# A change to a kernel

A Trainium2 kernel in raw Bass. Each change is traced through the code before it is run; then its result is given, and at the end why.

## The inputs

From the reference program:

~~~python
kernel_name = 'mk_metaformer_d1_conv_nhwc256_8ee2c2'
~~~

The reference program's inputs, by name, type and shape:

~~~text
x: float32 [4, 48, 48, 256]
L0_conv_sin: float32 [48, 48, 32]
L0_conv_cos: float32 [48, 48, 32]
L0_conv_mask: float32 [8, 2304, 2304]
L0_conv_Wq: float32 [256, 256]
L0_conv_bq: float32 [256]
L0_conv_Wk: float32 [256, 256]
L0_conv_bk: float32 [256]
L0_conv_Wv: float32 [256, 256]
L0_conv_bv: float32 [256]
L0_conv_dw_w: float32 [5, 5, 1, 256]
L0_conv_dw_b: float32 [256]
L0_conv_Wo: float32 [256, 256]
L0_conv_bo: float32 [256]
L0_ffn_W_gat: float32 [256, 16]
L0_ffn_att_src: float32 [4, 4]
L0_ffn_att_dst: float32 [4, 4]
L0_ffn_b_gat: float32 [16]
L0_ffn_ln_gamma: float32 [16]
L0_ffn_ln_beta: float32 [16]
L0_ffn_W1: float32 [4, 256, 512]
L0_ffn_b1: float32 [4, 512]
L0_ffn_W2: float32 [4, 512, 256]
L0_ffn_b2: float32 [4, 256]
L0_ffn_edge_index: int32 [2, 1048576]
~~~

## The kernel

This version passes the check below. Parts that the changes do not touch are left out, as marked.

~~~python
from contextlib import ExitStack
import numpy as np
import concourse.bass as bass
from concourse import mybir
F32 = mybir.dt.float32
F16 = mybir.dt.float16
BF16 = mybir.dt.bfloat16
I32 = mybir.dt.int32
I16 = mybir.dt.int16
U32 = mybir.dt.uint32
ALU = mybir.AluOpType
ACT = mybir.ActivationFunctionType
AX = mybir.AxisListType
REDUCE_MAX = bass.bass_isa.ReduceOp.max
B, H, W, C = 4, 48, 48, 256
NH, HD = 8, 32
N = H * W
M = B * N
P = 128
CC = C // P
TG = 3
GT = TG * P
GI = N // GT
NG = M // GT
GR = GT // W
PH, PW = H + 4, W + 4
VS = 3 * HD
# ... lines 28 to 30 left out
NX, GF, GHD = 4, 512, 4
HF = GHD * NX
TR = HF + GHD
E = 1048576
EC = E // P
ET = 16
# ... lines 37 to 40 left out
FT = FG * P
# ... lines 42 to 47 left out
class Steps:
    def __init__(self, eng, sem, start=0):
        self.eng, self.sem, self.start, self.n = eng, sem, start, 0
    def __call__(self, ins, lag=0):
        self.mark(ins)
        if self.n > lag:
            self.eng.wait_ge(self.sem, self.start + self.n - lag)
# ... lines 55 to 57 left out
    def wait(self):
        self.eng.wait_ge(self.sem, self.start + self.n)
# ... lines 60 to 62 left out
    def sb(self, name, shape, dt=F32):
        return self.ctx.enter_context(self.nc.sbuf_tensor(f"{self.tag}_{name}", shape, dt))
    def ps(self, name, shape, dt=F32):
        return self.ctx.enter_context(self.nc.psum_tensor(f"{self.tag}_{name}", shape, dt))
    def sem(self, name):
        return self.ctx.enter_context(self.nc.semaphore(f"{self.tag}_{name}"))
def make_identity(pool, ident, sem):
    pool.memset(ident[:, :], 0.0).then_inc(sem, 1)
# ... lines 71 to 73 left out
def part_wait(eng, passed):
    eng.sem_inc(passed, 1)
# ... lines 76 to 89 left out
def project_and_pack(nc, a, scr):
    BITS = EC.bit_length() - 1
    ctx = ExitStack()
    with ctx:
# ... lines 94 to 100 left out
        ident = s.sb("ident", [P, P])
# ... lines 102 to 105 left out
        cos = s.sb("cos", [P, N])
        sin = s.sb("sin", [P, N])
# ... lines 108 to 112 left out
        hi = [[s.sb(f"hi{i}{j}", [P, CC, GT], F16) for j in range(2)] for i in range(2)]
        lo = [[s.sb(f"lo{i}{j}", [P, CC, GT], F16) for j in range(2)] for i in range(2)]
        v_chan = [s.sb(f"v_chan{i}", [P, CC, GT]) for i in range(2)]
        v_tok = s.sb("v_tok", [P, TG, C])
        v_stack = [s.sb(f"v_stack{i}", [P, TG, NH, VS], F16) for i in range(2)]
# ... lines 118 to 122 left out
        before = s.sb("before", [P, EC], I16)
# ... lines 124 to 140 left out
        turn_done = s.sem("turn_done")
# ... lines 142 to 146 left out
        hi_ok = s.sem("hi_ok")
# ... lines 148 to 153 left out
        stored = [s.sem(f"stored{i}") for i in range(2)]
# ... lines 155 to 169 left out
        def _(sp):
            for par in range(2):
                sp.sem_inc(stored[par], 16)
            for i, n in enumerate(["Wq", "Wq_swap", "Wk", "Wk_swap", "Wv"]):
                sp.dma_start(w[i][:, :, :], a[n].rearrange("(k p) n -> p k n", p=P)).then_inc(const_in, 16)
            for i, n in enumerate(["bq", "bq_swap", "bk", "bk_swap", "bv"]):
                sp.dma_start(bias[:, i, :], a[n]).then_inc(const_in, 16)
            sp.dma_start(bv_row[:, :], a["bv_row"].to_broadcast([P, C])).then_inc(const_in, 16)
            for r in range(P // HD):
                sp.dma_start(cos[r * HD:(r + 1) * HD, :], a["cos"]).then_inc(const_in, 16)
                sp.dma_start(sin[r * HD:(r + 1) * HD, :], a["sin"]).then_inc(const_in, 16)
# ... lines 181 to 184 left out
            for b in range(B):
                sp.dma_start(scr["v_pad"].rearrange("(m p) b n -> b p m n", p=P)[b],
                             zeros[:, None, :].to_broadcast([P, CC, PH * PW])).then_inc(zeroed, 16)
            sp.wait_ge(zeroed, 1 + 16 * B)
            sp.wait_ge(ident_ok, 4)
            with sp.Fori(0, B) as b:
                with sp.Fori(0, GI // 2) as gp:
                    for par in range(2):
                        g = b * GI + gp * 2 + par
                        tok = g * GT
                        for i, name in enumerate(["q_parts", "k_parts"]):
                            dst = scr[name].rearrange("(m h) (s d) n -> s m h d n", m=CC, d=HD)
                            sp.wait_ge(parts_ok, 2 * g + i + 1)
                            for sl, part in enumerate([hi, hi, lo, lo] if i == 0 else [hi, lo, hi, lo]):
                                for m in range(CC):
                                    sp.dma_start(dst[sl, m, :, :, bass.ds(tok, GT)], part[i][par][:, m, :])\
                                        .then_inc(stored[par], 16)
                        sp.wait_ge(v_ok, g + 1)
                        dst = scr["v_pad"].rearrange("(m p) b (r w) -> m p b r w", p=P, w=PW)
                        for m in range(CC):
                            sp.dma_start(dst[m, :, b, bass.ds(gp * 2 * GR + par * GR + 2, GR), 2:2 + W],
                                           v_chan[par][:, m, :].rearrange("p (r w) -> p r w", w=W))\
                                .then_inc(stored[par], 16)
                        dst = scr["v_stack"].rearrange("b h p (g k) -> b g p h k", k=TG * VS)
                        for t in range(TG):
                            sp.dma_start(dst[b, gp * 2 + par, :, :, t * VS:(t + 1) * VS],
                                           v_stack[par][:, t, :, :]).then_inc(stored[par], 16)
            for par in range(2):
                sp.wait_ge(stored[par], 16 + 16 * STORES * NG // 2)
# ... lines 214 to 219 left out
        def _(pool):
            make_identity(pool, ident, ident_ok)
            for i in range(2):
                pool.memset(v_stack[i][:, :, :, 2 * HD:], 1.0).then_inc(ident_ok, 1)
            with pool.Fori(0, NG // 2) as i:
# ... lines 225 to 232 left out
        def _(pe):
# ... lines 234 to 237 left out
            with pe.Fori(0, NG // 2) as i:
                for par in range(2):
# ... lines 240 to 242 left out
                    for t in range(TG):
                        for m in range(CC):
                            last = pe.transpose(t_ps[:, m, t * P:(t + 1) * P], x_norm[par][:, t, m * P:(m + 1) * P],
                                                ident[:, :])
                    last.then_inc(turn_done, 1)
                    pe.wait_ge(turn_done, g + 1)
                    pe.sem_inc(norm_free, 1)
                    pe.wait_ge(xT_ok, 2 + 2 * g + 2)
                    for n in range(12):
# ... lines 252 to 256 left out
                        if n < 10:
                            wi, m = (n % 4, n // 4) if n < 8 else (4, n - 8)
                            for k in range(CC):
                                last = pe.matmul(o_ps[:, bank, :GT], w[wi][:, k, m * P:(m + 1) * P], xT[:, k, :],
                                                 start=(k == 0), stop=(k == CC - 1))
                        else:
                            for t in ([0, 1] if n == 10 else [2]):
                                for k in range(CC):
                                    last = pe.matmul(o_ps[:, bank, (t % 2) * C:(t % 2 + 1) * C],
                                                     xT[:, k, t * P:(t + 1) * P], w[4][:, k, :],
                                                     start=(k == 0), stop=(k == CC - 1))
                        last.then_inc(lin_done, 1)
        @block.scalar
        def _(act):
# ... lines 271 to 273 left out
            act.mul(bias[:, 2:4, :], bias[:, 2:4, :], HD ** -0.5).then_inc(act_const, 1)
# ... lines 275 to 277 left out
            with act.Fori(0, NG // 2) as i:
                for par in range(2):
# ... lines 280 to 282 left out
                    act.wait_ge(turn_done, g + 1)
                    for m in range(CC):
                        if m == 0:
                            act.wait_ge(lin_done, 12 + 12 * g)
                        act.activation(xT[:, m, :], t_ps[:, m, :GT], ACT.Identity).then_inc(xT_ok, 1)
                    for n in range(8):
# ... lines 289 to 292 left out
                        act.activation(lin[:, wi, m, :], o_ps[:, wi, :GT], ACT.Identity, bias=bias[:, wi, m:m + 1],
                                       scale=1.0 if wi < 2 else HD ** -0.5).then_inc(lin_taken, 1)
                    act.wait_ge(stored[par], 16 + 16 * STORES * i)
                    for m in range(CC):
                        act.wait_ge(lin_done, 12 + 12 * g + 9 + m)
                        act.activation(v_chan[par][:, m, :], o_ps[:, 4 + m, :GT], ACT.Identity,
                                       bias=bias[:, 4, m:m + 1]).then_inc(v_rows_taken, 1)
                    for n in range(2):
                        act.wait_ge(turned_ok, 2 * g + n + 1)
                        act.activation(hi[n][par][:, :, :], turned[n][:, :, :], ACT.Identity).then_inc(hi_ok, 1)
                    act.wait_ge(v_tok_ok, g + 1)
                    act.activation(v_stack[par][:, :, :, 0:HD], v_tok[:, :, :].rearrange("p t (h d) -> p t h d", d=HD),
                                   ACT.Identity, scale=V_SCALE).then_inc(v_hi_ok, 1)
        @block.vector
        def _(dve):
# ... lines 308 to 316 left out
            def normalise(g, i, par, started):
# ... lines 318 to 324 left out
                for t in range(TG):
                    last = dve.tensor_scalar(x_norm[par][:, t, :], x_in[par][:, t, :], mean_var[:, t, 0:1],
                                             rstd[:, t:t + 1], ALU.subtract, ALU.mult)
                last.then_inc(norm_ok, 1)
# ... lines 329 to 331 left out
            def edge_keys():
                dve.wait_ge(edge_in, 32)
                pack(dve.tensor_scalar(dropped[:, :], key[:, :], float(M), None, ALU.is_ge))
                pack(dve.tensor_tensor_scan(before[:, :], dropped[:, :], dropped[:, :], 0.0, ALU.add, ALU.max))
# ... lines 336 to 338 left out
                dve.tensor_scalar(kept[:, :], before[:, EC - 1:EC], -1.0, float(EC), ALU.mult, ALU.add).then_inc(kept_ok, 1)
# ... lines 340 to 351 left out
            for g in range(NG):
# ... lines 353 to 361 left out
                here = bass.ds(g % GI * GT, GT)
                dve.wait_ge(stored[par], 16 + 16 * STORES * i)
                for n in range(2):
# ... lines 365 to 368 left out
                                           cos[:, None, here].to_broadcast([P, CC, GT]), ALU.mult))
                    dve.tensor_tensor(turned[n][:, :, :], turned[n][:, :, :], tmp[:, :, :],
                                      ALU.add).then_inc(turned_ok, 1)
                    dve.wait_ge(turned_ok, 2 * g + n + 1)
                    dve.sem_inc(lin_free, 1)
                dve.wait_ge(lin_done, 12 + 12 * g + 12)
                dve.tensor_tensor(v_tok[:, 0:2, :], o_ps[:, 4, :].rearrange("p (t c) -> p t c", t=2),
                                  bv_row[:, None, :].to_broadcast([P, 2, C]), ALU.add).then_inc(v_rows_taken, 1)
                dve.tensor_tensor(v_tok[:, 2, :], o_ps[:, 5, 0:C], bv_row[:, :], ALU.add)\
                    .then_inc(v_rows_taken, 1)
                dve.wait_ge(v_rows_taken, 4 * g + 8)
                dve.sem_inc(v_tok_ok, 1)
                for n in range(2):
                    dve.wait_ge(hi_ok, 2 * g + n + 1)
                    dve.tensor_tensor(lo[n][par][:, :, :], turned[n][:, :, :], hi[n][par][:, :, :],
                                      ALU.subtract).then_inc(parts_ok, 1)
                dve.wait_ge(parts_ok, 2 * g + 2)
                dve.wait_ge(v_hi_ok, g + 1)
                for t in range(TG):
                    step(dve.scalar_tensor_tensor(
                        out=v_stack[par][:, t, :, HD:2 * HD],
                        in0=v_tok[:, t, :].rearrange("p (h d) -> p h d", d=HD), scalar=V_SCALE,
                        in1=v_stack[par][:, t, :, 0:HD], op0=ALU.mult, op1=ALU.subtract))
                dve.sem_inc(v_ok, 1)
            move(NG // 2 - 1)
            for bit in range(NG // 2, BITS):
                find_movers(bit)
                move(bit)
            pack(dve.memset(tail[:, :], 0))
            dve.wait_ge(most_ok, 1)
# ... lines 399 to 407 stand in the diff
    T_RING, PART_RING = 3, 6
    ctx = ExitStack()
    with ctx:
        s = Space(nc, ctx, "att")
        q_sb = [s.sb(f"q{b}", [P, GT], F16) for b in range(B)]
        k_sb = [s.sb(f"k{b}", [P, N], F16) for b in range(B)]
        v_sb = [s.sb(f"v{b}", [P, JM, VS], F16) for b in range(B)]
        mask = [s.sb(f"mask{t}", [P, N]) for t in range(TG)]
        prob = [s.sb(f"prob{i}", [P, TG, N]) for i in range(2)]
        row_max = [s.sb(f"row_max{i}", [P, TG, 3]) for i in range(2)]
# ... lines 418 to 425 stand in the diff
        turn_ps = [s.ps(f"turn{i}", [P, 512]) for i in range(T_RING)]
        out_ps = s.ps("out_ps", [P, 512])
        ident_ok = s.sem("ident_ok")
        q_in = [s.sem(f"q_in{b}") for b in range(B)]
        k_in = [s.sem(f"k_in{b}") for b in range(B)]
        v_in = [s.sem(f"v_in{b}") for b in range(B)]
        mask_in = [s.sem(f"mask_in{t}") for t in range(TG)]
        score_done = s.sem("score_done")
        score_taken = s.sem("score_taken")
        max_ok = s.sem("max_ok")
        exp_ok = s.sem("exp_ok")
# ... lines 437 to 447 stand in the diff
            for b in range(B):
                if b == 3:
                    for t in range(TG):
                        if not first:
                            sp.wait_ge(score_taken, 2 + SPI * it - UC + 3 * t + 3)
                        sp.dma_start(mask[t][:, :], a["mask"].rearrange("h (g t p) m -> h g t p m", t=TG, p=P)[h, g, t])\
                            .then_inc(mask_in[t], 16)
                if not first:
                    sp.wait_ge(score_done, SPI * it - SPI + UC * b + UC)
                sp.dma_start(q_sb[b][:, :], scr["q_parts"][h, :, bass.ds(g * GT + b * N, GT)]).then_inc(q_in[b], 16)
                if new_head:
                    sp.dma_start(k_sb[b][:, :], scr["k_parts"][h, :, b * N:(b + 1) * N]).then_inc(k_in[b], 16)
            if new_head:
                for b in range(B):
                    if not first:
                        sp.wait_ge(av_done, PART_RING + JPI * it - JPI + JPU * (b + 1))
                    sp.dma_start(v_sb[b][:, :, :], scr["v_stack"][b, h].rearrange("p (j v) -> p j v", v=VS))\
                        .then_inc(v_in[b], 16)
        @block.sync
        def _(sp):
            loads(sp, 0, 0, True, True)
            with sp.Fori(1, GI) as g:
                loads(sp, 0, g, False, False)
            with sp.Fori(1, NH) as h:
                loads(sp, h, 0, True, False)
                with sp.Fori(1, GI) as g:
                    loads(sp, h, g, False, False)
# ... lines 475 to 491 stand in the diff
            static = isinstance(it, int)
            for k in ks:
                b, c = k // UC, k % UC
                if not (static and it >= ITER):
                    t, part = c // 3, c % 3
                    if c == 0:
                        pe.wait_ge(q_in[b], it * 16 + 16)
                        pe.wait_ge(k_in[b], h * 16 + 16)
                    pe.wait_ge(score_taken, it * SPI + k + 1)
                    for c0, n in ((0, 512), (512, KC - 512)):
                        last = pe.matmul(score_ps[k % 2][:, c0:c0 + n], q_sb[b][:, t * P:(t + 1) * P],
                                         k_sb[b][:, part * KC + c0:part * KC + c0 + n], start=True, stop=True)
                    last.then_inc(score_done, 1)
                for jj in range(2):
                    j = 2 * (k - TURN_LAG) + jj
                    if not (static and not 0 <= it * JPI + j < ITER * JPI):
# ... lines 508 to 514 stand in the diff
                        last.then_inc(turn_done, 1)
                    j -= AV_LAG
                    if not (static and not 0 <= it * JPI + j < ITER * JPI):
                        ab, aj = j // JPU % B, j % JPU
# ... lines 519 to 528 stand in the diff
        def _(pe):
            pe.sem_inc(turn_done, 2 * JPU)
            pe.sem_inc(av_done, PART_RING)
            pe.wait_ge(ident_ok, 2)
            pe_steps(pe, 0, 0, True, 0, range(SPI))
            with pe.Fori(1, GI) as g:
                pe_steps(pe, 0, g, False, g, range(SPI))
            with pe.Fori(1, NH) as h:
                pe_steps(pe, h, 0, True, h * GI, range(SPI))
                with pe.Fori(1, GI) as g:
                    pe_steps(pe, h, g, False, h * GI + g, range(SPI))
            pe_steps(pe, NH, 0, True, ITER, DRAIN)
        def act_steps(act, it, ks):
            static = isinstance(it, int)
            for k in ks:
                e = k - EXP_LAG
                if not (static and not 0 <= it * SPI + e < ITER * SPI):
                    b, c = e // UC % B, e % UC
                    t, part = c // 3, c % 3
                    if part == 0:
                        act.wait_ge(max_ok, it * B * TG + e // 3 + 1)
                    span = prob[b % 2][:, t, part * KC:(part + 1) * KC]
                    act.activation(span, span, ACT.Exp, bias=neg_max[b % 2][:, t:t + 1]).then_inc(exp_ok, 1)
                for jj in range(2):
                    j = 2 * (k - TURN_LAG) + jj
                    if not (static and not 0 <= it * JPI + j < ITER * JPI + AV_LAG):
                        tj = j % JPU
# ... lines 556 to 562 stand in the diff
                            ub = u % B
                            act.wait_ge(av_done, PART_RING + it * JPI + (u + 1) * JPU)
                            act.wait_ge(stored[ub % 2], 48 * (it * 2 + u // 2))
                            act.activation(out_sb[ub % 2][:, :], out_ps[:VS, :GT], ACT.Identity).then_inc(evac_ok, 1)
        @block.scalar
        def _(act):
            act_steps(act, 0, range(SPI))
            with act.Fori(1, ITER) as it:
                act_steps(act, it, range(SPI))
            act_steps(act, ITER, DRAIN)
        def dve_steps(dve, it, ks):
            static = isinstance(it, int)
            for k in ks:
                b, c = k // UC, k % UC
                if not (static and it >= ITER):
                    t, part = c // 3, c % 3
                    if b == 0 and part == 0:
                        dve.wait_ge(mask_in[t], it * 16 + 16)
                    dve.wait_ge(score_done, it * SPI + k + 1)
                    dve.wait_ge(turn_done, it * JPI + b * JPU + (part + 1) * JPU // 3)
                    part_wait(dve, passed)
                    dve.tensor_tensor_reduce(out=prob[b % 2][:, t, part * KC:(part + 1) * KC],
                                             in0=score_ps[k % 2][:, :KC], in1=mask[t][:, part * KC:(part + 1) * KC],
                                             scale=1.0, scalar=-3e38, op0=ALU.add, op1=ALU.max,
                                             accum_out=row_max[b % 2][:, t, part:part + 1]).then_inc(score_taken, 1)
                    if part == 2:
                        dve.wait_ge(score_taken, 2 + it * SPI + k + 1)
                        part_wait(dve, passed)
                        dve.tensor_tensor_reduce(out=junk[:, :], in0=row_max[b % 2][:, t, :], in1=shift[:, :],
                                                 scale=-1.0, scalar=3e38, op0=ALU.add, op1=ALU.min,
# ... lines 593 to 599 stand in the diff
                                          hi[tj % PART_RING][:, :], ALU.subtract).then_inc(lo_ok, 1)
# ... lines 601 to 607 stand in the diff
            with dve.Fori(1, ITER) as it:
                dve_steps(dve, it, range(SPI))
            dve_steps(dve, ITER, DRAIN)
def mix_and_normalise(nc, a, scr):
    TAPS = 25
    PE_TAPS = list(range(13, TAPS))
    DVE_TAPS = list(range(13))
    WIN = (GR + 4) * PW
    NP = len(PE_TAPS)
    ctx = ExitStack()
    with ctx:
        s = Space(nc, ctx, "mix")
        att = [s.sb(f"att{i}", [P, 3, CC, GT]) for i in range(2)]
        denom = s.sb("denom", [P, NH * M // P])
        win = [s.sb(f"win{i}", [P, CC, WIN]) for i in range(2)]
        x_res = [s.sb(f"x_res{i}", [P, TG, C]) for i in range(2)]
        acc = s.sb("acc", [P, CC, GT])
        yT = [s.sb(f"yT{i}", [P, CC, GT]) for i in range(2)]
        x2 = [s.sb(f"x2{i}", [P, TG, C]) for i in range(2)]
        x_norm = s.sb("x_norm", [P, TG, C])
        tT = [s.sb(f"tT{i}", [P, CC, GT]) for i in range(2)]
        node = [s.sb(f"node{i}", [P, TG, HF + 2 * GHD]) for i in range(2)]
        prod = s.sb("prod", [P, 2, TG, HF])
        stats = s.sb("stats", [P, TG, 6])
        mean_var = s.sb("mean_var", [P, TG, 2])
        rstd = s.sb("rstd", [P, TG])
        newton = s.sb("newton", [P, TG])
        eps = s.sb("eps", [P, 1])
        ident = s.sb("ident", [P, P])
        diag = s.sb("diag", [P, CC, NP, P])
# ... lines 638 to 664 left out
        turn_done = s.sem("turn_done")
# ... lines 666 to 668 left out
        stored = [s.sem(f"stored{i}") for i in range(2)]
# ... lines 670 to 678 left out
        def _(sp):
# ... lines 680 to 687 left out
            sp.dma_start(denom[:, :], scr["att_sum"].rearrange("h (q n) -> (h q) n", q=P // NH)).then_inc(denom_in, 16)
# ... lines 689 to 691 left out
            def load(b, gi, g, par):
                for k in range(2):
                    sp.dma_start(att[par][:, k, :, :],
                                 scr["att"].rearrange("k (m p) n -> k p m n", p=P)[k, :, :, bass.ds(g * GT, GT)])\
                        .then_inc(in_ready[par], 16)
                for m in range(CC):
                    sp.dma_start(att[par][:, 2, m, :],
                                 scr["denom"].rearrange("(m h) n -> m h n", m=CC)[m, :, None, bass.ds(g * GT, GT)]
                                 .to_broadcast([P // HD, HD, GT])).then_inc(in_ready[par], 16)
                sp.dma_start(win[par][:, :, :],
                             scr["v_pad"].rearrange("(m p) b n -> b p m n", p=P)[b, :, :, bass.ds(gi * (GR * PW), WIN)])\
                    .then_inc(in_ready[par], 16)
            with sp.Fori(0, B) as b:
                with sp.Fori(0, GI // 2) as gp:
                    for par in range(2):
                        sp.wait_ge(in_free, b * GI + gp * 2 + par + 1)
                        load(b, gp * 2 + par, b * GI + gp * 2 + par, par)
# ... lines 709 to 711 left out
        def _(pool):
            make_identity(pool, ident, ident_ok)
            pool.wait_ge(const_in, 16 * NCONST)
            with pool.Fori(0, NG // 2) as i:
                for par in range(2):
# ... lines 717 to 720 left out
                    pool.tensor_tensor(x_res[par][:, :, :], x_res[par][:, :, :],
                                       bo_row[:, None, :].to_broadcast([P, TG, C]), ALU.add).then_inc(x_res_ok, 1)
        def pairs(eng, step, last):
            for par in range(2):
                step(par, 0, par, par == 0)
            with eng.Fori(1, NG // 2) as i:
                for par in range(2):
                    step(2 * i + par, i, par, False)
            last()
        @block.scalar
        def _(act):
            def turn(g, i, par):
                act.wait_ge(turn_done, g + 1)
                for m in range(CC):
                    act.activation(tT[par][:, m, :], t_ps[:, m, :GT], ACT.Identity).then_inc(tT_ok, 1)
                act.wait_ge(tT_ok, 2 * g + 2)
                act.dma_start(tT_v[:, :, bass.ds(g * GT, GT)], tT[par][:, :, :]).then_inc(stored[par], 16)
                act.wait_ge(node_ok, g + 1)
                act.dma_start(node_v[g], node[par][:, :, :]).then_inc(stored[par], 16)
            def one(g, i, par, first):
                act.wait_ge(x2_ok, g + 1)
                act.dma_start(x2_v[g], x2[par][:, :, :]).then_inc(stored[par], 16)
# ... lines 743 to 747 left out
            for par in range(2):
                act.wait_ge(stored[par], 48 * NG // 2)
        @block.tensor
        def _(pe):
            def conv(g, i, par):
                pe.wait_ge(in_ready[par], 80 * i + 80)
                for m in range(CC):
                    view = win[par][:, m, :].rearrange("p (r w) -> p r w", w=PW)
                    for n, q in enumerate(PE_TAPS):
                        last = pe.matmul(conv_ps[m][:, :GT], diag[:, m, n, :],
                                         view[:, q // 5:q // 5 + GR, q % 5:q % 5 + W],
                                         start=(n == 0), stop=(n == NP - 1))
                last.then_inc(conv_done, 1)
            def turn(g, par):
                pe.wait_ge(norm_ok, g + 1)
                for t in range(TG):
                    for m in range(CC):
                        last = pe.transpose(t_ps[:, m, t * P:(t + 1) * P], x_norm[:, t, m * P:(m + 1) * P], ident[:, :])
                last.then_inc(turn_done, 1)
                pe.wait_ge(tT_ok, 2 * g + 2)
                for t in range(TG):
                    for k in range(CC):
                        last = pe.matmul(h_ps[:, t, :], tT[par][:, k, t * P:(t + 1) * P], w_gat[:, k, :],
                                         start=(k == 0), stop=(k == CC - 1))
                last.then_inc(h_done, 1)
            def one(g, i, par, first):
# ... lines 774 to 776 left out
                for t in range(TG):
                    for k in range(CC):
                        last = pe.matmul(o_ps[:, t, :], yT[par][:, k, t * P:(t + 1) * P], wo[:, k, :],
                                         start=(k == 0), stop=(k == CC - 1))
                last.then_inc(o_done, 1)
# ... lines 782 to 789 left out
        def _(dve):
# ... lines 791 to 798 left out
            for m in range(CC):
                for n, q in enumerate(PE_TAPS):
                    last = dve.tensor_scalar(diag[:, m, n, :], ident[:, :], taps[:, m, q:q + 1], None, ALU.mult)
            last.then_inc(const_ok, 1)
            def mix(g, i, par):
                dve.wait_ge(in_ready[par], 80 * i + 80)
                step(dve.tensor_tensor(att[par][:, 0, :, :], att[par][:, 0, :, :], att[par][:, 1, :, :], ALU.add))
                step(dve.scalar_tensor_tensor(out=acc[:, :, :], in0=att[par][:, 0, :, :], scalar=1.0 / V_SCALE,
                                              in1=att[par][:, 2, :, :], op0=ALU.mult, op1=ALU.mult))
                for q in DVE_TAPS:
                    for m in range(CC):
                        view = win[par][:, m, :].rearrange("p (r w) -> p r w", w=PW)
                        sums = acc[:, m, :].rearrange("p (r w) -> p r w", w=W)
                        step(dve.scalar_tensor_tensor(out=sums, in0=view[:, q // 5:q // 5 + GR, q % 5:q % 5 + W],
                                                      scalar=taps[:, m, q:q + 1], in1=sums,
                                                      op0=ALU.mult, op1=ALU.add), lag=1)
                step.wait()
                dve.wait_ge(conv_done, g + 1)
                for m in range(CC):
                    dve.scalar_tensor_tensor(out=yT[par][:, m, :], in0=conv_ps[m][:, :GT], scalar=dw_b[:, m:m + 1],
                                             in1=acc[:, m, :], op0=ALU.add, op1=ALU.add).then_inc(yT_ok, 1)
                dve.wait_ge(yT_ok, 2 * g + 2)
                dve.sem_inc(in_free, 1)
            def features(g, par):
# ... lines 823 to 827 left out
                for k in range(2):
                    last = dve.tensor_reduce(node[par][:, :, HF + k * GHD:HF + (k + 1) * GHD],
                                             prod[:, k, :, :].rearrange("p t (h x) -> p t h x", x=NX), AX.X, ALU.add)
                last.then_inc(node_ok, 1)
# ... lines 832 to 835 left out
            def one(g, i, par, first):
# ... lines 837 to 839 left out
                if not (isinstance(i, int) and i == 0):
                    dve.wait_ge(stored[par], 48 * i)
                dve.tensor_tensor(x2[par][:, :, :], o_ps[:, 0:TG, :], x_res[par][:, :, :], ALU.add).then_inc(x2_ok, 1)
# ... lines 843 to 851 left out
                for t in range(TG):
                    last = dve.tensor_scalar(x_norm[:, t, :], x2[par][:, t, :], mean_var[:, t, 0:1],
                                             rstd[:, t:t + 1], ALU.subtract, ALU.mult)
                last.then_inc(norm_ok, 1)
# ... lines 856 to 860 left out
def aggregate(nc, a, scr):
# ... lines 862 to 866 left out
    AROWS = LO * TR
# ... lines 868 to 871 left out
    with ctx:
# ... lines 873 to 885 left out
        lo = s.sb("lo", [P, ET])
        hi = s.sb("hi", [P, ET])
# ... lines 888 to 893 left out
        part = [s.sb(f"part{i}", [P, ET, TR], F16) for i in range(3)]
        one_lo = s.sb("one_lo", [P, ET, LO], F16)
        spread = [[s.sb(f"spread{i}{k}", [P, ET, LO, TR], F16) for k in range(3)] for i in range(2)]
        one_hi = [s.sb(f"one_hi{i}", [P, HI], F16) for i in range(B_RING)]
        iota_i = s.sb("iota_i", [P, HI], I32)
        iota_hi = s.sb("iota_hi", [P, HI], F16)
# ... lines 900 to 910 left out
        ident = s.sb("ident", [P, P])
# ... lines 912 to 955 left out
        evac_ok = s.sem("evac_ok")
# ... lines 957 to 962 left out
        stored = s.sem("stored")
        block = ctx.enter_context(nc.Block())
        def edge_loop(eng, body, group=None):
# ... lines 966 to 978 left out
        def by_range(eng, loop):
            eng.wait_ge(wide_ok, 1)
# ... lines 981 to 986 left out
        def _(sp):
            sp.dma_start(counts[:, :], scr["counts"]).then_inc(const_in, 16)
            sp.dma_start(nodes[:, :, :], scr["nodes"].rearrange("(t p) f -> p t f", p=P)).then_inc(const_in, 16)
            for dst, n in ((b_gat, "b_gat"), (gamma, "ln_gamma"), (beta, "ln_beta")):
                sp.dma_start(dst[:, :], a[n].to_broadcast([P, HF])).then_inc(const_in, 16)
# ... lines 992 to 1030 left out
            sp.dma_start(scr["gates"].rearrange("(t p) f -> p t f", p=P), gates[:, :, :]).then_inc(stored, 16)
            sp.wait_ge(stored, 16)
# ... lines 1033 to 1083 left out
        def _(pe):
# ... lines 1085 to 1092 left out
            def hide(g, e):
                if e == 0:
                    pe.wait_ge(t_in, 16 * g + 16)
                for c in range(FC):
                    for k in range(CC):
                        last = pe.matmul(h_ps[:, c, :FT], w1[:, k, e, c * P:(c + 1) * P], tT[:, k, :],
                                         start=(k == 0), stop=(k == CC - 1))
                    last.then_inc(h_done, 1)
            def output(g, e):
                pe.wait_ge(gelu_ok, (g * NX + e) * FC + FC)
                pe.wait_ge(y_taken, g * NX + e + 1)
                for t in range(FG):
                    for c in range(FC):
                        last = pe.matmul(y_ps[:, t, :], hidden[:, c, t * P:(t + 1) * P], w2[:, e, c, :],
                                         start=(c == 0), stop=(c == FC - 1))
                last.then_inc(y_done, 1)
# ... lines 1109 to 1112 left out
            def edges(parts, dt):
                def body(c, with_group):
                    for par in range(2):
                        pe.wait_ge(spread_ok, 2 * c + par + 1)
                        for t in range(ET):
                            pe.wait_ge(one_ok, (2 * c + par) * ET + t + 1)
                            for k in range(parts):
                                weights = spread[par][k][:, t, :, :].rearrange("p l f -> p (l f)")
                                for n in range(3):
                                    last = pe.matmul(acc[:AROWS, n, :], weights.bitcast(dt),
                                                     one_hi[t % B_RING][:, n * 512:(n + 1) * 512].bitcast(dt),
                                                     start=False, stop=False, skip_group_check=True)
                            last.then_inc(tile_done, 1)
# ... lines 1126 to 1131 left out
            for n in range(3):
                last = pe.matmul(acc[:AROWS, n, :], zeros[:, 0:AROWS], zeros[:, :], start=False, stop=True,
                                 skip_group_check=True)
            last.then_inc(acc_done, 1)
            pe.wait_ge(evac_ok, 1)
# ... lines 1137 to 1143 left out
        def _(dve):
# ... lines 1145 to 1203 left out
            def take_output(g, e):
                dve.wait_ge(y_stored[e % 2], 16 + 16 * (g * (NX // 2) + e // 2))
                dve.wait_ge(y_done, 1 + g * NX + e + 1)
                dve.tensor_tensor(y[e % 2][:, :, :], y_ps[:, :, :],
                                  b2_row[:, e, None, :].to_broadcast([P, FG, C]), ALU.add).then_inc(y_taken, 1)
            def process(n, i, par, parts, dt, g):
# ... lines 1210 to 1224 left out
                whole = val
                for k in range(parts - 1):
                    step(dve.tensor_copy(pieces[k], whole[:, :, :]))
                    last = k == parts - 2
                    step(dve.tensor_tensor(pieces[k + 1] if last else rest[:, :, :], whole[:, :, :], pieces[k],
                                           ALU.subtract))
                    whole = rest
# ... lines 1232 to 1265 left out
            dve.tensor_copy(acc_sb[:, :].rearrange("p (n c) -> p n c", n=3), acc[:AROWS, :, :]).then_inc(evac_ok, 1)
# ... lines 1267 to 1312 left out
def combine(nc, scr, out):
    RING = 4
    ctx = ExitStack()
    with ctx:
# ... lines 1317 to 1323 left out
        stored = [s.sem(f"stored{i}") for i in range(RING)]
# ... lines 1325 to 1330 left out
        def _(sp):
            sp.dma_start(gates[:, :, :], scr["gates"].rearrange("(t p) f -> p t f", p=P)).then_inc(gates_in, 16)
            for r in range(RING):
                sp.sem_inc(stored[r], 16)
            with sp.Fori(0, NFG // RING) as i:
                for r in range(RING):
                    sp.wait_ge(stored[r], 16 + 16 * i)
# ... lines 1338 to 1340 left out
        def _(act):
            with act.Fori(0, NFG // RING) as i:
                for r in range(RING):
                    act.wait_ge(total_ok, i * RING + r + 1)
                    act.dma_start(out_v[i * RING + r], total[r][:, :, :]).then_inc(stored[r], 16)
            for r in range(RING):
                act.wait_ge(stored[r], 16 + 16 * NFG // RING)
# ... lines 1348 to 1389 left out
def metaformer(nc, a, out):
# ... lines 1391 to 1398 left out
    scr = {n: nc.dram_tensor(f"scr_{n}", shape, dt, kind="Internal").ap() for n, (shape, dt) in shapes.items()}
# ... lines 1400 to 1417 left out
~~~

## The check

Each version is built for the chip and then run in the instruction-level simulator with its race detector on. The run must end, and the outputs must be finite and agree with the reference within bounds. A version can fail by a data race, a semaphore race, a deadlock, NaN or inf, wrong values, a read of memory that it has not written, or a refusal by the build. The simulator fills memory that was never written with NaN and refuses most reads of bytes that still belong to an earlier tile.

## Change 1, to the kernel above

~~~diff
--- before.py
+++ after.py
@@ -399,9 +399,10 @@
             pack(dve.tensor_copy(count[:, 0:1], most[:, :]))
             dve.tensor_copy(count[:, 1:2], kept[:, :]).then_inc(packed, 1)
 def attend(nc, a, scr):
+    WHOLE = (4, 10, 16)
     UC = 9
     KC = N // 3
-    EXP_LAG, TURN_LAG, AV_LAG = 3, 12, 3
+    EXP_LAG, TURN_LAG, AV_LAG = 3, 13, 3
     SPI = B * UC
     JPU, JPI = JM, B * JM
     ITER = NH * GI
@@ -418,8 +419,11 @@
         neg_max = [s.sb(f"neg_max{i}", [P, TG]) for i in range(2)]
         shift = s.sb("shift", [P, 3])
         junk = s.sb("junk", [P, 3])
-        hi = [s.sb(f"hi{i}", [P, GT], F16) for i in range(PART_RING)]
-        lo = [s.sb(f"lo{i}", [P, GT], F16) for i in range(PART_RING)]
+        pair = [s.sb(f"pair{i}", [P, 2 * GT], F16) for i in range(PART_RING)]
+        hi = [p[:, 0:GT] for p in pair]
+        lo = [p[:, GT:] for p in pair]
+        whole = [p[:, :].bitcast(F32) for p in pair]
+        v_whole = [s.sb(f"v_whole{b}", [P, len(WHOLE), VS]) for b in range(B)]
         out_sb = [s.sb(f"out{i}", [VS, GT]) for i in range(2)]
         ident = s.sb("ident", [P, P])
         score_ps = [s.ps(f"score{i}", [P, 1024]) for i in range(2)]
@@ -437,11 +441,19 @@
         turn_done = s.sem("turn_done")
         hi_ok = s.sem("hi_ok")
         lo_ok = s.sem("lo_ok")
+        v_whole_ok = s.sem("v_whole_ok")
         av_done = s.sem("av_done")
         evac_ok = s.sem("evac_ok")
         stored = [s.sem(f"stored{i}") for i in range(2)]
         shift_ok = s.sem("shift_ok")
         passed = s.sem("passed")
+        def splits(j):
+            return j // JPU * (JPU - len(WHOLE)) + sum(1 for k in range(j % JPU) if k not in WHOLE)
+        def wait_chunk(eng, it, j):
+            if j % JPU in WHOLE:
+                eng.wait_ge(hi_ok, it * JPI + j + 1)
+            else:
+                eng.wait_ge(lo_ok, it * splits(JPI) + splits(j + 1))
         block = ctx.enter_context(nc.Block())
         def loads(sp, h, g, new_head, first):
             it = h * GI + g
@@ -475,17 +487,30 @@
         @block.gpsimd
         def _(pool):
             make_identity(pool, ident, ident_ok)
+            for b in range(B):
+                pool.memset(v_whole[b][:, :, HD:2 * HD], 0.0)
+                pool.memset(v_whole[b][:, :, 2 * HD:], 1.0)
+            def unit(h, g, b):
+                if isinstance(g, int):
+                    pool.wait_ge(v_in[b], h * 16 + 16)
+                    for i, j in enumerate(WHOLE):
+                        last = pool.tensor_tensor(v_whole[b][:, i, 0:HD], v_sb[b][:, j, 0:HD], v_sb[b][:, j, HD:2 * HD],
+                                                  ALU.add)
+                    last.then_inc(v_whole_ok, 1)
+                u = (h * GI + g) * B + b
+                pool.wait_ge(evac_ok, u + 1)
+                dst = scr["att"].rearrange("k (h d) n -> h k d n", d=HD)
+                for k in range(2):
+                    pool.dma_start(dst[h, k, :, bass.ds(g * GT + b * N, GT)],
+                                   out_sb[b % 2][k * HD:(k + 1) * HD, :]).then_inc(stored[b % 2], 16)
+                pool.dma_start(scr["att_sum"][bass.ds(h, 1), bass.ds(g * GT + b * N, GT)],
+                               out_sb[b % 2][2 * HD:2 * HD + 1, :]).then_inc(stored[b % 2], 16)
             with pool.Fori(0, NH) as h:
-                with pool.Fori(0, GI) as g:
+                for b in range(B):
+                    unit(h, 0, b)
+                with pool.Fori(1, GI) as g:
                     for b in range(B):
-                        u = (h * GI + g) * B + b
-                        pool.wait_ge(evac_ok, u + 1)
-                        dst = scr["att"].rearrange("k (h d) n -> h k d n", d=HD)
-                        for k in range(2):
-                            pool.dma_start(dst[h, k, :, bass.ds(g * GT + b * N, GT)],
-                                           out_sb[b % 2][k * HD:(k + 1) * HD, :]).then_inc(stored[b % 2], 16)
-                        pool.dma_start(scr["att_sum"][bass.ds(h, 1), bass.ds(g * GT + b * N, GT)],
-                                       out_sb[b % 2][2 * HD:2 * HD + 1, :]).then_inc(stored[b % 2], 16)
+                        unit(h, g, b)
             for i in range(2):
                 pool.wait_ge(stored[i], 48 * ITER * B // 2)
         def pe_steps(pe, h, g, new_head, it, ks):
@@ -508,7 +533,8 @@
                         tb, tj = j // JPU % B, j % JPU
                         if tj == 0:
                             pe.wait_ge(exp_ok, it * SPI + (j // JPU) * UC + UC)
-                        pe.wait_ge(lo_ok, it * JPI + j + 1)
+                        if not (static and it * JPI + j < T_RING):
+                            wait_chunk(pe, it, j - T_RING)
                         for t in range(TG):
                             last = pe.transpose(turn_ps[tj % T_RING][:, t * P:(t + 1) * P],
                                                 prob[tb % 2][:, t, tj * P:(tj + 1) * P], ident[:, :])
@@ -519,10 +545,18 @@
                         if aj == 0:
                             pe.wait_ge(v_in[ab], h * 16 + (0 if new_head and j < 0 else 16))
                             pe.wait_ge(evac_ok, it * B + j // JPU)
-                        pe.wait_ge(lo_ok, T_RING + it * JPI + j + 1)
-                        for part in (hi, lo):
-                            last = pe.matmul(out_ps[:VS, :GT], v_sb[ab][:, aj, :], part[aj % PART_RING][:, :],
-                                             start=(aj == 0 and part is hi), stop=(aj == JPU - 1 and part is lo))
+                        wait_chunk(pe, it, j)
+                        if aj in WHOLE:
+                            if aj == WHOLE[0]:
+                                pe.wait_ge(v_whole_ok, h * B + (ab + 1 - B if new_head and j < 0 else
+                                                                ab + 1 if new_head else B))
+                            last = pe.matmul(out_ps[:VS, :GT], v_whole[ab][:, WHOLE.index(aj), :],
+                                             whole[aj % PART_RING], start=(aj == 0), stop=(aj == JPU - 1))
+                        else:
+                            for part in (hi, lo):
+                                last = pe.matmul(out_ps[:VS, :GT], v_sb[ab][:, aj, :], part[aj % PART_RING][:, :],
+                                                 start=(aj == 0 and part is hi),
+                                                 stop=(aj == JPU - 1 and part is lo))
                         last.then_inc(av_done, 1)
         DRAIN = range(0, TURN_LAG + 2)
         @block.tensor
@@ -556,7 +590,8 @@
                         if not (static and not 0 <= it * JPI + j < ITER * JPI):
                             act.wait_ge(turn_done, 2 * JPU + it * JPI + j + 1)
                             act.wait_ge(av_done, it * JPI + j + 1)
-                            act.activation(hi[tj % PART_RING][:, :], turn_ps[tj % T_RING][:, :GT], ACT.Identity)\
+                            part = (whole if tj in WHOLE else hi)[tj % PART_RING]
+                            act.activation(part[:, :], turn_ps[tj % T_RING][:, :GT], ACT.Identity)\
                                 .then_inc(hi_ok, 1)
                         if tj == AV_LAG - 1 and not (static and it * JPI + j < JPU):
                             u = j // JPU - 1
@@ -593,7 +628,7 @@
                                                  accum_out=neg_max[b % 2][:, t:t + 1]).then_inc(max_ok, 1)
                 for jj in range(2):
                     j = 2 * (k - TURN_LAG) + jj
-                    if not (static and not 0 <= it * JPI + j < ITER * JPI):
+                    if not (static and not 0 <= it * JPI + j < ITER * JPI) and j % JPU not in WHOLE:
                         tj = j % JPU
                         dve.wait_ge(hi_ok, it * JPI + j + 1)
                         dve.tensor_tensor(lo[tj % PART_RING][:, :], turn_ps[tj % T_RING][:, :GT],
@@ -601,7 +636,6 @@
         @block.vector
         def _(dve):
             dve.sem_inc(score_taken, 2)
-            dve.sem_inc(lo_ok, T_RING)
             dve.memset(shift[:, :], -P_SHIFT).then_inc(shift_ok, 1)
             dve.wait_ge(shift_ok, 1)
             dve_steps(dve, 0, range(SPI))
~~~

### Trace

**Step 1. The hunks in order.**
1. `attend` gets `WHOLE = (4, 10, 16)`, and `TURN_LAG` goes from 12 to 13.
2. `hi`/`lo` become halves of `pair[i]` ([P, 768] F16), `whole` is the F32 bitcast of each, and `v_whole[b]` is [P, 3, 96] F32.
3. New semaphore `v_whole_ok`, helpers `splits` and `wait_chunk`.
4. Pool: memsets of `v_whole`, a `unit` function with adds reading `v_sb[b]`, and the g loop peeled.
5. PE turn: the wait on `lo_ok` becomes `wait_chunk(pe, it, j - T_RING)`.
6. PE av: `wait_chunk(pe, it, j)`, and an fp32 matmul for whole chunks.
7. ACT copies into `whole` or `hi`.
8. DVE skips whole chunks, and the initial `sem_inc(lo_ok, T_RING)` goes.

**Step 2. Constants.** N = 2304, GT = 384, GI = 6, KC = 768, UC = 9, SPI = 36. `JM` is on a left-out line, but v_sb covers N tokens in chunks of 128, so JM = 18. Two chunks per step over 36 steps give JPI = 72 = 4 * 18, which agrees.

**Step 3. Slots and operands.** 4, 10 and 16 modulo 6 are all 4, so slot 4 is always whole. `pair` has 1536 bytes a partition, which is 384 fp32, matching `turn_ps[...][:, :GT]`. The matmul has both operands fp32 in SBUF, stationary [128, 96], moving [128, 384], and its output fits the one bank of `out_ps`. Start falls on aj 0 and stop on aj 17, both split chunks, so the group flags stay proper. The growth is 4 * 3 * 96 * 4 = 4608 bytes, small beside the roughly 136 KiB in use. The Pool adds touch SBUF only, as the PSUM page of the Trainium skill demands of GpSimd.

**Step 4. Values of v_whole.** Columns 0:32 hold high plus low, 32:64 hold 0.0 and 64:96 hold 1.0. The later sum of the two `att` planes and the denominator row keep their meaning. All three ranges are written by Pool before `last.then_inc(v_whole_ok, 1)`. Each Q7 core runs its shares in order, and completion needs all eight, so the last add covers the earlier memsets.

**Step 5. Can v_sb or v_whole be overwritten under a reader?** SP reloads v_sb[b] for head h+1 after `av_done` covers unit (h, 5, b). PE passed the `v_whole_ok` wait for that head earlier, so Pool's read is ordered before it. Pool rewrites `v_whole[b]` only after `v_in[b]` reaches (h+1)*16+16, which follows that same `av_done` wait. Both directions close.

**Step 6. v_whole_ok targets.** In head 0, g = 0, units 0 to 2 wait for 1, 2, 3. Unit 3's aj 4 is j = 58, so the turn index is 61, which is k = 43, that is in g = 1, j = -14, waiting for h*4 + 4. That is right. In the drain, h = 8 gives 32 + 4 - 4 = 32, the total. Pool makes unit b's sum after `evac_ok` of unit b-1, which PE itself needs at aj 0. No cycle arises here.

**Step 7. splits and the removed initial count.** splits(15) = 15 - 2 = 13, the split chunks among 0..14. splits(72) = 60. The old wait, with T_RING pre-added, asked for chunks up to j-3. The new one asks for the same chunk, and the guard skips the first three. For a negative argument of `splits` in a dynamic trip, floor division gives -1 * 15 or -2 * 15 plus the count, which is consistent. The slot writer still waits `av_done, it*JPI + j + 1` with 6 pre-added. Counts agree.

**Step 8. Does TURN_LAG = 13 keep the engines' circular waits open?** The DVE score block writes `prob[b % 2]` after

`dve.wait_ge(turn_done, it * JPI + b * JPU + (part + 1) * JPU // 3)`

and PE pre-adds `2 * JPU` = 36. At it = 0:
- k = 18 (b 2, part 0): target 42, real 6, turn 5. It needs chunk 2, DVE step 14. Open.
- k = 19 (part 1): target 48, real 12, turn 11. It needs chunk 8, DVE step 17. Open.
- k = 20 (part 2): target 54, real 18, turn 17. It needs chunk 14.

Chunk 14 satisfies 14 = 2 * (k - 13) + jj at k = 20, jj = 0. That is the same DVE step 20.

**Step 9. Follow it.** In `dve_steps`, the score block of a step comes first and `for jj in range(2)` after it. DVE at step 20 stands at turn_done >= 54. It has made split chunks 0..13 without 4 and 10, so `lo_ok` is 12.

PE: step 20 issues its score and turns 14 and 15, which need chunks 11 and 12 (DVE steps 18 and 19). Step 21 waits `score_taken` >= 22, that is 20 real, met by DVE steps 0..19. Turn 16 needs chunk 13, DVE step 19 jj 1, done. Turn 17 calls `wait_chunk(pe, 0, 14)`: 14 is not in WHOLE, so `lo_ok` >= 13. It has 12. turn_done stays at 36 + 17 = 53.

DVE needs 54 and PE needs 13, each from behind the other's wait.

**Step 10. Does anything else supply either count?** `lo_ok` is incremented only by the DVE subtract, and its initial increment is gone. Even its old value was matched by a larger target. `turn_done` is incremented only by PE after the start. ACT's `hi_ok` for chunk 14 does not help, since the wait is on `lo_ok`. With lag 12, chunk 14 fell at 14 = 2 * (k - 12), k = 19, before the blocking wait, so the old order was open by one step.

**Step 11. Anything met earlier?** A prior race on slot 4 would need ACT to write before the matmul of chunk j-6, which `av_done` prevents. DVE no longer reads the whole chunks' PSUM, and PE's reuse of that bank waits `hi_ok`, so no bank collision is seen.

**Step 12. Weighing.** The stall at iteration 0, step 20 of `attend` holds on every schedule, since it rests only on program order and counts. Nothing certain was found before it. The forecast is a deadlock: DVE waiting on turn 17, PE waiting on low part 14.

Verdict before the run: it deadlocks (chance of passing: 3 in 100).

### Result

The version deadlocked.

~~~text
DeadlockException: Deadlock detected!
simulate(): machine quiescent with 20 timeline(s) still parked — deadlock:
  Core 0: DVE waits for PE, PE waits for DVE.
  The program has branches, so an instruction said to be still to come may never run.
  Core 0: DVE is stuck at I-6970 (EventSemaphore, just before kernel.py:619): att_turn_done (Sem155) is 53 and must be >= 54. PE I-2983 (Matmult, kernel.py:539) would add 1, but comes 2 instructions after I-2981, where PE is stuck; 270 more instructions would add to it.
  Core 0: PE is stuck a
~~~

## Trying a fix

Steps 8 to 10 of the trace hold. The message's att_turn_done of 53 against 54 on DVE is 36 pre-added plus turns 0 to 16, at step 20. PE's own part is cut, but the step places it before turn 17, short of low part 14. The line that set it off is `TURN_LAG` = 13.

~~~diff
--- before.py
+++ after.py
@@ -403,5 +403,5 @@
     UC = 9
     KC = N // 3
-    EXP_LAG, TURN_LAG, AV_LAG = 3, 13, 3
+    EXP_LAG, TURN_LAG, AV_LAG = 3, 12, 3
     SPI = B * UC
     JPU, JPI = JM, B * JM
~~~

With lag 12, low part 14 is made in DVE step 19, before the wait of step 20, and each later unit repeats that margin. The whole chunks stay. `wait_chunk` asks for the same chunks or less than the old waits, `DRAIN` follows the lag, and aj 4 of unit 2 keeps its `v_whole_ok` target. No space is added. The remaining risk is a race or wrong value around `v_whole` in later heads, which the stall hid. Chance of passing: 90 in 100.

The patched version passed the check.

The check passed with only the lag put back to 12, so the run confirms the cause. It cannot vouch for a chip, where the patched version was not run. The patch cures the fault and adds no order. It gives up the extra step of lag, while the whole chunks stay. Another place, not run, is `dve_steps`: the low parts could be made ahead of the score block.

## Why change 1 failed

The deciding rule comes from the code: each engine takes its instructions in order, and after the initial increments each of the two counts has one source. A wait of DVE for reuse of `prob[b % 2]` must therefore rest only on low parts that DVE makes ahead of that wait. As `dve_steps` is written, with the score block first, that means an earlier step. Lag 12 gave that, by one step, and so protected the passing kernel. A chip would hang too: the Trainium skill's page on debugging hangs names unsatisfiable semaphore waits as a cause.

The trace in hindsight. Steps 8 to 10 decided it, and their numbers hold when recounted, as do splits(15) = 13, splits(72) = 60 and the `v_whole_ok` targets. Step 3 is off in "roughly 136 KiB in use": the printed buffers sum to about 128 KiB before the change and 133 KiB after, which decides nothing. Step 2 inferred JM, whose definition is on a left-out line; the printed target of 54 confirms JPU = 18. The failing run left the races closed in steps 5 and 11 untested over the later heads; the patched version ran to the end with that code and none was reported.

To carry over. When a software-pipeline lag grows, recompute for each wait which work of the waiting engine it depends on, also through the other engines, and whether that work still comes ahead of the wait in that engine's own order. Work in an earlier step, or earlier in the same step, is ahead of it; work later in the same step closes a cycle.
